# Three-layer graph network with mean, relational and attention message passing

A Trainium2 kernel in raw Bass, and a series of changes to it. Each change is traced through the code, then its result is given.

The kernel sorts 200000 edges by destination and by source into 1616 tiles of 128, and runs three graph layers over 6250 nodes held as 49 blocks of 128. Each phase is one or more blocks of per-engine programs. The edge loops run 101 iterations over two slots of eight tiles: the sync engine loads edge words, GpSimd gathers node rows, the vector engine builds one-hot matrices, the tensor engine multiplies them into PSUM, and the vector engine adds the sums into `acc`. The mean and projection phases work through the 49 blocks in seven rounds of seven. Everything is ordered by counting semaphores, and an initial increment on some of them lets the first round pass its waits.

## The inputs

The reference program's inputs, by name, type and shape:

~~~text
x: float32 [6250, 128]
src: int32 [200000]
dst: int32 [200000]
edge_attr_16: float32 [200000, 16]
edge_type_8: int32 [200000]
L0_gnn_W_l: float32 [128, 128]
L0_gnn_b_l: float32 [128]
L0_gnn_W_r: float32 [128, 128]
L1_gnn_coeff: float32 [8, 2]
L1_gnn_W: float32 [3, 128, 128]
L1_gnn_h_bias: float32 [128]
L1_gnn_loop_weight: float32 [128, 128]
L2_gnn_Wq: float32 [128, 128]
L2_gnn_bq: float32 [128]
L2_gnn_Wk: float32 [128, 128]
L2_gnn_bk: float32 [128]
L2_gnn_Wv: float32 [128, 128]
L2_gnn_bv: float32 [128]
L2_gnn_We: float32 [16, 128]
L2_gnn_Wskip: float32 [128, 128]
L2_gnn_bskip: float32 [128]
L2_gnn_Wbeta: float32 [384, 1]
~~~

## The kernel

This version passes the check below. Parts that the changes do not touch are left out, as marked.

~~~python
import concourse.bass as bass
from concourse import mybir
from concourse.alu_op_type import AluOpType as ALU
from contextlib import ExitStack
F32 = mybir.dt.float32
I32 = mybir.dt.int32
U16 = mybir.dt.uint16
BF16 = mybir.dt.bfloat16
F16 = mybir.dt.float16
ACT = mybir.ActivationFunctionType
AX = mybir.AxisListType
ENGINE = mybir.EngineType
P = 128
N, D, E = 6250, 128, 200000
NB = -(-N // P)
NT = N - (NB - 1) * P
HEADS, HC, ED = 4, 32, 16
RELS, BASES = 8, 2
EP, EC = 125, 1600
NBIN = NB + 1
G = 8
TILES = -(-(E // P + NB) // (2 * G)) * 2 * G
GROUPS = TILES // G
ITERS = GROUPS // 2
WD = 4
WS = 3 + ED
QE = HEADS * ED
QW = D + QE + HEADS
SC = 16
CQ = EC // 4
LB = 7
GAP = 256
LN_EPS = 1e-5
class Chain:
    def __init__(self, eng, sem):
        self.eng, self.sem, self.n = eng, sem, 0
    def link(self, ins):
        ins.then_inc(self.sem, 1)
        self.n += 1
        self.eng.wait_ge(self.sem, self.n)
def wide(stat, rows=NB):
    return stat.unsqueeze(2).to_broadcast([P, rows, D])
# ... lines 43 to 81 left out
def build(nc, x_in, src_in, dst_in, ea_in, et_in, wl_in, bl_in, wr_in, coeff_in, w1_in, hb_in, loop_in,
          wq_in, bq_in, wk_in, bk_in, wv_in, bv_in, we_in, wskip_in, bskip_in, wbeta_in, out):
    h_tab = nc.dram_tensor("h_tab", (NB * P, D), F32).ap()
    kv_tab = nc.dram_tensor("kv_tab", (NB * P, 2 * D), F32).ap()
    by_dst = nc.dram_tensor("by_dst", (TILES * P, WD), I32).ap()
    by_src = nc.dram_tensor("by_src", (TILES * P, WS), I32).ap()
    with ExitStack() as keep:
        def sb(name, shape, dt=F32, where=keep):
            return where.enter_context(nc.sbuf_tensor(name, list(shape), dt))
# ... lines 91 to 128 left out
def sort_phase(nc, x_in, src_in, dst_in, et_in, coeff_in, x, h, tmp, stat, ident, place, before,
               blk_dst, blk_src, eps, edge, h_tab, by_dst, by_src):
    dst_i, srcf, dstf, row_src = edge
    with ExitStack() as own:
        sb = lambda name, shape, dt=F32: own.enter_context(nc.sbuf_tensor(name, list(shape), dt))
        sem = lambda name: own.enter_context(nc.semaphore(name))
# ... lines 135 to 161 left out
        banks = [own.enter_context(nc.psum_tensor(f"sort_ps{s}", [P, 4, 512], F32)) for s in range(2)]
# ... lines 163 to 177 left out
        ZD, ZS = TILES * WD, TILES * WS
        with nc.Block() as block:
# ... lines 180 to 231 left out
            def _(act):
                act.wait_ge(sorted_dst, 1)
                def copies(i, s, at):
                    nc.scalar.activation(rows[:, s, :], row_dst[:, bass.ds(at, SC)], ACT.Copy)
                    nc.scalar.activation(words[:, s, :, 0:1], src_i[:, bass.ds(at, SC)].unsqueeze(2), ACT.Copy)
                    return nc.scalar.activation(words[:].bitcast(F32)[:, s, :, 1:WD], wordf[:, bass.ds(at, SC), :], ACT.Copy)
                norm_scalar(nc, act, stat, eps, var_ready, root_ready)
                stage_scalar(act, copies, staged, sent, 0, EC // (2 * SC))
            @block.vector
            def _(dve):
                ch = Chain(dve, steps)
                for s in range(2):
                    dve.nop(nofuse=True).then_inc(oh_used[s], 1)
                    dve.nop(nofuse=True).then_inc(slot_used[s], 1)
                nc.vector.memset(x[:, NB - 1, :], 0.0).then_inc(x_padded, 1)
                nc.vector.memset(zero, 0).then_inc(zero_ready, 1)
                dve.wait_ge(idx_loaded, 32)
                dve.wait_ge(consts, 1)
                nc.vector.tensor_copy(dstf[:], dst_i[:])
                def sort(turn, key, place_out, row_out, blk):
                    ch.link(nc.vector.tensor_scalar(int_a[0:EP, :], key[:], 7, None, ALU.logical_shift_right))
                    ch.link(nc.vector.tensor_scalar(int_b[0:EP, :], key[:], P - 1, None, ALU.bitwise_and))
                    ch.link(nc.vector.tensor_copy(binf[:], int_a[0:EP, :]))
                    ch.link(nc.vector.tensor_scalar(place_out, int_b[0:EP, :].unsqueeze(2), 1.0, None, ALU.add))
                    half = NBIN // 2
                    with dve.Fori(0, half) as i:
                        for s in range(2):
                            dve.wait_ge(oh_used[s], i + (turn * 2 * half + 1))
                            nc.vector.tensor_scalar(onehot[s][:], binf[:], bins[0:EP, bass.ds(2 * i + s, 1)], None,
                                                    ALU.is_equal).then_inc(oh_ready[s], 1)
                    dve.wait_ge(cnt_ready, turn + 1)
                    ch.link(nc.vector.tensor_copy(cnt[:].rearrange("p (c q) -> p c q", c=4), banks[0][:, :, 0:CQ]))
# ... lines 264 to 267 left out
                    ch.link(nc.vector.tensor_scalar(tint[:, 1:2], tint[:, 0:1], 7, None, ALU.logical_shift_right))
                    nc.vector.tensor_copy(tcol[:, 0:1], tint[:, 1:2]).then_inc(tiles_ready, 1)
                    dve.wait_ge(base_ready, turn + 1)
                    ch.link(nc.vector.tensor_copy(tcol[:, 1:2], banks[1][:, 0, 0:1]))
                    nc.vector.tensor_scalar(reached[:], tile_no[:], tcol[:, 1:2], None, ALU.is_ge).then_inc(reached_ready, 1)
                    ch.link(nc.vector.tensor_scalar(tcol[:, 2:3], tcol[:, 1:2], float(P), None, ALU.mult))
                    ch.link(nc.vector.tensor_scalar(int_a[:], cnt[:], tcol[:, 2:3], None, ALU.add))
# ... lines 275 to 279 left out
                    with dve.Fori(0, half) as i:
                        for s in range(2):
                            dve.wait_ge(slot_used[s], i + (turn * half + 1))
                            nc.vector.tensor_scalar(sel[s][:], ones[:, 0:EP], hilo[:, bass.ds(2 * i + s, 1)], None, ALU.mult)
                            nc.vector.tensor_scalar(onehot[s][:], binf[:], bins[0:EP, bass.ds(2 * i + s, 1)], None,
                                                    ALU.is_equal).then_inc(oh_ready[s], 1)
                        for s in range(2):
                            dve.wait_ge(oh_used[s], i + (turn * 2 * half + half + 2))
                            if s:
                                dve.wait_ge(slot_used[0], i + (turn * half + 2))
                            else:
                                dve.wait_ge(slot_used[1], i + (turn * half + 1))
                            dve.nop(nofuse=True)
                            nc.vector.copy_predicated(pos[0:EP, :].rearrange("p (c q) -> p c q", c=4),
                                                      onehot[s][:].bitcast(U16).rearrange("p (c q) -> p c q", c=4),
                                                      banks[s][0:EP, :, 0:CQ]).then_inc(slot_used[s], 1)
                    dve.wait_ge(slot_used[1], (turn + 1) * half + 1)
                    a, b = int_a[0:EP, :], int_b[0:EP, :]
                    c = int_p[0:EP, :]
# ... lines 299 to 314 left out
                sort(0, dst_i, wordf[:, :, 0:1], row_dst, blk_dst)
                nc.vector.memset(tcol[:, 0:1], 0.0).then_inc(sorted_dst, 1)
                dve.wait_ge(x_loaded, 32)
                dve.wait_ge(zeroed, 16 * (-(-ZD // (NB * D)) + -(-ZS // (NB * D))))
                norm_vector(nc, dve, ch, stat, x, h, tmp, var_ready, root_ready)
                nc.vector.memset(tcol[:, 0:1], 0.0).then_inc(h_ready, 1)
                sort(1, src_i, srcf[:].unsqueeze(2), row_src, blk_src)
            @block.tensor
            def _(pe):
                pe.wait_ge(consts, 1)
                half = NBIN // 2
                for turn in range(2):
                    if turn:
                        pe.wait_ge(slot_used[1], turn * half + 1)
                        pe.wait_ge(slot_used[0], turn * half + 1)
                    for c in range(4):
                        nc.tensor.matmul(banks[0][:, c, 0:CQ], twice[:, 0:P], zeros16[:], start=True, stop=False)
                    with pe.Fori(0, half) as i:
                        for s in range(2):
                            pe.wait_ge(oh_ready[s], i + turn * 2 * half + 1)
                            pe.nop(nofuse=True)
                            for c in range(4):
                                last = nc.tensor.matmul(banks[0][:, c, 0:CQ], twice[0:EP, bass.ds((P - s) - i * 2, P)],
                                                        onehot[s][:, c * CQ:(c + 1) * CQ], start=False, stop=False)
                            last.then_inc(oh_used[s], 1)
                    for c in range(4):
                        last = nc.tensor.matmul(banks[0][:, c, 0:CQ], twice[:, 0:P], zeros16[:], start=False, stop=True)
                    last.then_inc(cnt_ready, 1)
                    pe.wait_ge(tiles_ready, turn + 1)
                    nc.tensor.matmul(banks[1][:, 0, 0:1], lower[:], tcol[:, 0:1], start=True, stop=True).then_inc(base_ready, 1)
                    pe.wait_ge(reached_ready, turn + 1)
                    for c in range(4):
# ... lines 347 to 351 left out
                    with pe.Fori(0, half) as i:
                        for s in range(2):
                            pe.wait_ge(oh_ready[s], i + turn * 2 * half + half + 1)
                            pe.wait_ge(slot_used[s], i + (turn * half + 1))
                            for c in range(4):
                                cut = slice(c * CQ, (c + 1) * CQ)
                                nc.tensor.matmul(banks[s][0:EP, c, 0:CQ], before[0:EP, 0:EP], onehot[s][:, cut], start=True, stop=False)
                                last = nc.tensor.matmul(banks[s][0:EP, c, 0:CQ], sel[s][:], start[:, cut], start=False, stop=True)
                            last.then_inc(oh_used[s], 1)
def load_group(sp, table, words, g, ready):
    rows = table.rearrange("(g r) w -> g (r w)", r=P * G)
# ... lines 363 to 371 left out
def sum_phase(nc, tag, acc, cols, place, blk, sorted_edges, width, table):
    T2 = 2 * G
    with ExitStack() as own:
        sb = lambda name, shape, dt=F32: own.enter_context(nc.sbuf_tensor(f"{tag}_{name}", list(shape), dt))
        sem = lambda name: own.enter_context(nc.semaphore(f"{tag}_{name}"))
# ... lines 377 to 379 left out
        sums = [own.enter_context(nc.psum_tensor(f"{tag}_sums{s}", [P, G, GAP], F32)) for s in range(2)]
# ... lines 381 to 384 left out
        with nc.Block() as block:
            @block.sync
            def _(sp):
                with sp.Fori(0, ITERS) as i:
                    for s in range(2):
                        sp.wait_ge(summed, i * T2 + (s * G + G))
                        load_group(sp, sorted_edges, words[s], 2 * i + s, words_ready[s])
            @block.gpsimd
            def _(pool):
                with pool.Fori(0, ITERS) as i:
                    for s in range(2):
                        pool.wait_ge(words_ready[s], i * 16 + 16)
                        pool.wait_ge(summed, i * T2 + (s * G + G))
                        pool.nop(nofuse=True)
                        gather_group(pool, table, words[s], rows[s], D, rows_ready[s])
            @block.vector
            def _(dve):
                if cols > D:
                    for s in range(2):
                        nc.vector.memset(rows[s][:, :, D:cols], 1.0)
                nc.vector.memset(acc[:], 0.0).then_inc(added, T2)
                dve.nop(nofuse=True).then_inc(summed, T2)
                with dve.Fori(0, ITERS) as i:
                    for s in range(2):
                        dve.wait_ge(words_ready[s], i * 16 + 16)
                        one_hot(nc, onehot[s][:], place, words[s][:].bitcast(F32)[:, :, at:at + 1], G).then_inc(oh_ready, 1)
                        blocks = blocks_of(nc, ENGINE.DVE, blk, i * T2 + s * G, G)
                        for j in range(G):
                            if j % 2 == 0:
                                dve.wait_ge(summed, i * T2 + (s * G + j + 2 + T2))
                            dve.wait_ge(added, i * T2 + (s * G + j + T2))
                            a = acc[:, bass.ds(blocks[j], 1), :]
                            nc.vector.tensor_tensor(a, a, sums[s][:, j:j + 1, 0:cols], ALU.add).then_inc(added, 1)
            @block.tensor
            def _(pe):
                with pe.Fori(0, ITERS) as i:
                    for s in range(2):
                        pe.wait_ge(oh_ready, i * 2 + (s + 1))
                        pe.wait_ge(rows_ready[s], i * (16 * G) + 16 * G)
                        for j in range(G):
                            if j % 2 == 0:
                                pe.wait_ge(added, i * T2 + (s * G + j + 2))
                            nc.tensor.matmul(sums[s][:, j, 0:cols], onehot[s][:, j, :], rows[s][:, j, :],
                                             start=True, stop=True).then_inc(summed, 1)
def mean_phase(nc, acc, x, h, tmp, stat, ident, eps, wl_in, bl_in, wr_in, h_tab, edge, ea_in, by_src):
    dst_i, srcf, dstf, row_src = edge
    with ExitStack() as own:
        sb = lambda name, shape, dt=F32: own.enter_context(nc.sbuf_tensor(f"l0n_{name}", list(shape), dt))
        sem = lambda name: own.enter_context(nc.semaphore(f"l0n_{name}"))
        ps = lambda name: own.enter_context(nc.psum_tensor(f"l0n_{name}", [P, LB + 1, P], F32))
# ... lines 435 to 450 left out
        with nc.Block() as block:
# ... lines 452 to 473 left out
            def _(pool):
                scatter_pool(nc, pool, by_src, rows, words, staged, sent)
            @block.scalar
            def _(act):
                wf = words[:].bitcast(F32)
                def copies(i, s, at):
                    act.wait_ge(attr_ready[s], i * 16 + 16)
                    nc.scalar.activation(rows[:, s, :], row_src[:, bass.ds(at, SC)], ACT.Copy)
                    nc.scalar.activation(words[:, s, :, 0:1], dst_i[:, bass.ds(at, SC)].unsqueeze(2), ACT.Copy)
                    nc.scalar.activation(wf[:, s, :, 1:2], dstf[:, bass.ds(at, SC)].unsqueeze(2), ACT.Copy)
                    nc.scalar.activation(wf[:, s, :, 2:3], srcf[:, bass.ds(at, SC)].unsqueeze(2), ACT.Copy)
                    return nc.scalar.activation(wf[:, s, :, 3:WS], attr[s][:], ACT.Copy)
                stage_scalar(act, copies, staged, sent, 0, rounds // 2)
                norm_scalar(nc, act, stat, eps, var_ready, root_ready)
                stage_scalar(act, copies, staged, sent, rounds // 2, rounds)
            @block.vector
            def _(dve):
                ch = Chain(dve, steps)
                ch.link(nc.vector.tensor_scalar(stat[:, 0, :].unsqueeze(2), acc[:, :, D:D + 1], 1.0, None, ALU.max))
                ch.link(nc.vector.reciprocal(stat[:, 1, :], stat[:, 0, :]))
                dve.nop(nofuse=True).then_inc(turned, 1)
                dve.wait_ge(wT_ready, 1)
                nc.vector.tensor_copy(wT[:], ps_o[:, 0:2, :]).then_inc(wT_copied, 1)
                dve.wait_ge(w_loaded, 48)
                ch.link(nc.vector.tensor_tensor(x[:], x[:], bias[:].unsqueeze(1).to_broadcast([P, NB, D]), ALU.add))
                with dve.Fori(0, NB // LB) as i:
                    here = bass.ds(i * LB, LB)
                    dve.wait_ge(turned, i + 1)
                    nc.vector.tensor_tensor(a7[:], acc[:, here, 0:D], stat[:, 1, here].unsqueeze(2).to_broadcast([P, LB, D]), ALU.mult)
                    nc.vector.tensor_copy(h7[:], h[:, here, :]).then_inc(taken, 1)
                    dve.wait_ge(turned, i + 2)
                    nc.vector.tensor_copy(aT[:], ps_a[:, 0:LB, :])
                    nc.vector.tensor_copy(hT[:], ps_h[:, 0:LB, :]).then_inc(copied, 1)
                    dve.wait_ge(product, i + 1)
                    nc.vector.tensor_tensor(x[:, here, :], x[:, here, :], ps_o[:, 0:LB, :], ALU.add).then_inc(summed, 1)
                dve.wait_ge(summed, NB // LB)
                norm_vector(nc, dve, ch, stat, x, h, tmp, var_ready, root_ready)
                nc.vector.memset(stat[:, 0, 0:1], 0.0).then_inc(h_ready, 1)
            @block.tensor
            def _(pe):
                pe.wait_ge(w_loaded, 48)
                for k in range(2):
                    last = nc.tensor.transpose(ps_o[:, k, :], w_raw[:, k, :], ident[:])
                last.then_inc(wT_ready, 1)
                pe.wait_ge(wT_copied, 1)
                pe.nop(nofuse=True)
                with pe.Fori(0, NB // LB) as i:
                    pe.wait_ge(taken, i + 1)
                    for src, dst in ((a7, ps_a), (h7, ps_h)):
                        for j in range(LB):
                            last = nc.tensor.transpose(dst[:, j, :], src[:, j, :], ident[:])
                    last.then_inc(turned, 1)
                    pe.wait_ge(copied, i + 1)
                    for j in range(LB):
                        nc.tensor.matmul(ps_o[:, j, :], aT[:, j, :], wT[:, 0, :], start=True, stop=False)
                        last = nc.tensor.matmul(ps_o[:, j, :], hT[:, j, :], wT[:, 1, :], start=False, stop=True)
                    last.then_inc(product, 1)
def relation_phase(nc, acc, place, before, blk_dst, blk_src, by_dst, by_src, h_tab, rep):
    T2 = 2 * G
    with ExitStack() as own:
        sb = lambda name, shape, dt=F32: own.enter_context(nc.sbuf_tensor(f"l1_{name}", list(shape), dt))
        sem = lambda name: own.enter_context(nc.semaphore(f"l1_{name}"))
        ps = lambda name, shape: own.enter_context(nc.psum_tensor(f"l1_{name}", shape, F32))
# ... lines 537 to 553 left out
        with nc.Block() as block:
            @block.sync
            def _(sp):
                with sp.Fori(0, ITERS) as i:
                    for s in range(2):
                        sp.wait_ge(added, i * T2 + (s * G + G))
                        load_group(sp, by_dst, words_d[s], 2 * i + s, dready[s])
                        sp.wait_ge(kept, i * (2 * T2) + (2 * s * G + 2 * G))
                        load_group(sp, by_src, words_s[s], 2 * i + s, sready[s])
            @block.gpsimd
            def _(pool):
                with pool.Fori(0, ITERS) as i:
                    for s in range(2):
                        pool.wait_ge(dready[s], i * 16 + 16)
                        pool.wait_ge(scaled, i * T2 + (s * G + G))
                        pool.nop(nofuse=True)
                        gather_group(pool, h_tab, words_d[s], rows[s], D, rows_ready[s])
            @block.scalar
            def _(act):
                with act.Fori(0, ITERS) as i:
                    for s in range(2):
                        act.wait_ge(rows_ready[s], i * (16 * G) + 16 * G)
                        act.wait_ge(summed, i * T2 + (s * G + G))
                        for j in range(G):
                            for b in range(BASES):
                                last = nc.scalar.activation(msg[:, j, b * D:(b + 1) * D], rows[s][:, j, :], ACT.Copy,
                                                            scale=words_d[s][:].bitcast(F32)[:, j, 2 + b:3 + b])
                            last.then_inc(scaled, 1)
            @block.vector
            def _(dve):
                nc.vector.memset(rep[:], 0.0).then_inc(cleared, 1)
                nc.vector.memset(unseen[:], 1.0).then_inc(kept, 2 * T2)
                nc.vector.memset(acc[:], 0.0).then_inc(added, T2)
                dve.nop(nofuse=True).then_inc(scaled, T2)
                dve.nop(nofuse=True).then_inc(summed, G)
                dve.wait_ge(cleared, 1)
                with dve.Fori(0, ITERS) as i:
                    for s in range(2):
                        blocks_d = blocks_of(nc, ENGINE.DVE, blk_dst, i * T2 + s * G, G)
                        blocks_s = blocks_of(nc, ENGINE.DVE, blk_src, i * T2 + s * G, G)
                        dve.wait_ge(sready[s], i * 16 + 16)
                        one_hot(nc, onehot_s[:], place, words_s[s][:].bitcast(F32)[:, :, 2:3], G).then_inc(ohs_ready, 1)
                        dve.wait_ge(dready[s], i * 16 + 16)
                        one_hot(nc, onehot[:], place, words_d[s][:].bitcast(F32)[:, :, 1:2], G).then_inc(oh_ready, 1)
                        for q in range(2):
                            cut = slice(q * G // 2, (q + 1) * G // 2)
                            dve.wait_ge(ranked, i * 4 + 2 * s + q + 1)
                            nc.vector.scalar_tensor_tensor(first[:, cut, :], rank[:, cut, :], 0.0, onehot_s[:, cut, :],
                                                           ALU.is_equal, ALU.mult).then_inc(firsts, 1)
                        for j in range(G):
                            t = i * T2 + (s * G + j)
                            r = rep[:, bass.ds(blocks_s[j], 1), :]
                            u = unseen[:, bass.ds(blocks_s[j], 1), :].rearrange("p a o -> p (a o)")
                            if j == 0:
                                dve.wait_ge(picked, i * 2 + s + 1)
                            dve.wait_ge(kept, t * 2 + 2 * T2)
                            nc.vector.scalar_tensor_tensor(r, pick[:, j:j + 1, 0:WS - 1], u, r, ALU.mult, ALU.add).then_inc(kept, 1)
                            if j % 2 == 0:
                                dve.wait_ge(summed, t + (2 + G))
                            dve.wait_ge(added, t + T2)
                            a = acc[:, bass.ds(blocks_d[j], 1), :]
                            nc.vector.tensor_tensor(a, a, sums[:, j:j + 1, :], ALU.add).then_inc(added, 1)
                            dve.wait_ge(kept, t * 2 + (2 * T2 + 1))
                            nc.vector.scalar_tensor_tensor(u, pick[:, j, 1:2], 0.0, u, ALU.is_equal, ALU.mult).then_inc(kept, 1)
            @block.tensor
            def _(pe):
                with pe.Fori(0, ITERS) as i:
                    for s in range(2):
                        pe.wait_ge(ohs_ready, i * 2 + s + 1)
                        for j in range(G):
                            last = nc.tensor.matmul(rank[:, j, :], before[:], onehot_s[:, j, :], start=True, stop=True)
                            if j % (G // 2) == G // 2 - 1:
                                last.then_inc(ranked, 1)
                        for j in range(G):
                            if j % (G // 2) == 0:
                                pe.wait_ge(firsts, i * 4 + 2 * s + j // (G // 2) + 1)
                            last = nc.tensor.matmul(pick[:, j, 0:WS - 1], first[:, j, :], words_s[s][:].bitcast(F32)[:, j, 1:WS],
                                                    start=True, stop=True)
                        last.then_inc(picked, 1)
                        pe.wait_ge(oh_ready, i * 2 + s + 1)
                        for j in range(G):
                            if j % 2 == 0:
                                pe.wait_ge(added, i * T2 + (s * G + j + 2 + G))
                            pe.wait_ge(scaled, i * T2 + (s * G + j + 1 + T2))
                            nc.tensor.matmul(sums[:, j, :], onehot[:, j, :], msg[:, j, :], start=True, stop=True).then_inc(summed, 1)
def project_phase(nc, acc, x, h, tmp, stat, ident, eps, w1_in, hb_in, loop_in, wq_in, bq_in, wk_in, bk_in,
                  wv_in, bv_in, we_in, wskip_in, bskip_in, kv_tab, qtab, skip):
    QS = D + QE + D
    with ExitStack() as own:
        sb = lambda name, shape, dt=F32: own.enter_context(nc.sbuf_tensor(f"l2p_{name}", list(shape), dt))
        sem = lambda name: own.enter_context(nc.semaphore(f"l2p_{name}"))
# ... lines 645 to 663 left out
        LOADS = 14
        R = NB // LB
        def first_half():
            with ExitStack() as mem:
                ps_i = [mem.enter_context(nc.psum_tensor(f"l2p_ps_i{k}", [P, LB + 1, P], F32)) for k in range(3)]
                ps_o = mem.enter_context(nc.psum_tensor("l2p_ps_o", [P, LB + 1, P], F32))
                with nc.Block() as block:
                    @block.sync
                    def _(sp):
                        def load(to, of):
                            sp.dma_start(to, of).then_inc(loaded, 16)
                        for k in range(3):
                            load(w1[:, k, :], w1_in[k])
                        load(w1[:, 3, :], loop_in)
                        load(bias1[:], hb_in.unsqueeze(0).to_broadcast([P, D]))
                        load(wqs[:, 0:D], wq_in)
                        load(wqs[:, D + QE:QS], wskip_in)
                        load(wkv[:, 0:D], wk_in)
                        load(wkv[:, D:2 * D], wv_in)
                        load(we[:], we_in)
                        load(bqs[:, 0:D], bq_in.unsqueeze(0).to_broadcast([P, D]))
                        load(bqs[:, D + QE:QS], bskip_in.unsqueeze(0).to_broadcast([P, D]))
                        load(bkv[:, 0:D], bk_in.unsqueeze(0).to_broadcast([P, D]))
                        load(bkv[:, D:2 * D], bv_in.unsqueeze(0).to_broadcast([P, D]))
                        load(bq_col[:], bq_in.unsqueeze(1))
                    @block.scalar
                    def _(act):
                        with act.Fori(0, R) as i:
                            here = bass.ds(i * LB, LB)
                            act.wait_ge(turned, i + 1)
                            nc.scalar.activation(in7[:, 0], h[:, here, :], ACT.Copy)
                            nc.scalar.activation(in7[:, 1], acc[:, here, 0:D], ACT.Copy)
                            nc.scalar.activation(in7[:, 2], acc[:, here, D:2 * D], ACT.Copy).then_inc(taken, 1)
                        norm_scalar(nc, act, stat, eps, var_ready, root_ready)
                    @block.vector
                    def _(dve):
                        ch = Chain(dve, steps)
                        dve.nop(nofuse=True).then_inc(turned, 1)
                        dve.wait_ge(loaded, 16 * (LOADS + 1))
                        ch.link(nc.vector.tensor_tensor(w1[:, 0, :], w1[:, 0, :], w1[:, 3, :], ALU.add))
                        ch.link(nc.vector.memset(we_heads[:], 0.0))
                        nc.vector.tensor_copy(bq_wide[:], bq_col[:].to_broadcast([P, P]))
                        dve.wait_ge(wT, 1)
                        nc.vector.tensor_copy(wqT[:], ps_o[:, 0, :])
                        for k in range(HEADS):
                            part = slice(k * HC, (k + 1) * HC)
                            last = nc.vector.tensor_copy(we_heads[part, k * ED:(k + 1) * ED], ps_o[part, 4, 0:ED])
# ... lines 711 to 715 left out
                        with dve.Fori(0, R) as i:
                            here = bass.ds(i * LB, LB)
                            dve.wait_ge(turned, i + 2)
                            for k in range(3):
                                last = nc.vector.tensor_copy(inT[:, k], ps_i[k][:, 0:LB, :])
                            last.then_inc(copied, 1)
                            dve.wait_ge(product, i + 1)
                            nc.vector.tensor_tensor(x[:, here, :], x[:, here, :], ps_o[:, 0:LB, :], ALU.add).then_inc(summed, 1)
                        dve.wait_ge(summed, R)
                        norm_vector(nc, dve, ch, stat, x, h, tmp, var_ready, root_ready)
                    @block.tensor
                    def _(pe):
                        pe.wait_ge(loaded, 16 * (LOADS + 1))
                        nc.tensor.transpose(ps_o[:, 0, :], wqs[:, 0:D], ident[:])
                        nc.tensor.transpose(ps_o[:, 4, 0:ED], we[:], ident[0:ED, 0:ED]).then_inc(wT, 1)
                        pe.wait_ge(wT_copied, 1)
                        nc.tensor.matmul(ps_o[:, 0, 0:QE], wqT[:], we_heads[:], start=True, stop=True)
                        nc.tensor.matmul(ps_o[:, 4, 0:QE], bq_wide[:], we_heads[:], start=True, stop=True).then_inc(wqe, 1)
                        pe.wait_ge(ready, 1)
                        pe.nop(nofuse=True)
                        with pe.Fori(0, R) as i:
                            pe.wait_ge(taken, i + 1)
                            for k in range(3):
                                for j in range(LB):
                                    last = nc.tensor.transpose(ps_i[k][:, j, :], in7[:, k, j, :], ident[:])
                            last.then_inc(turned, 1)
                            pe.wait_ge(copied, i + 1)
                            for j in range(LB):
                                for k in range(3):
                                    last = nc.tensor.matmul(ps_o[:, j, :], inT[:, k, j, :], w1[:, k, :], start=(k == 0), stop=(k == 2))
                            last.then_inc(product, 1)
        def second_half():
            with ExitStack() as mem:
                ps_t = mem.enter_context(nc.psum_tensor("l2p_ps_t", [P, LB + 1, P], F32))
                ps_qs = [mem.enter_context(nc.psum_tensor(f"l2p_qs{k}", [P, 512], F32)) for k in range(3)]
                ps_kv = [mem.enter_context(nc.psum_tensor(f"l2p_kv{k}", [P, 512], F32)) for k in range(3)]
                with nc.Block() as block:
                    @block.sync
                    def _(sp):
                        rows = kv_tab.rearrange("(r b p) c -> r p b c", b=LB, p=P)
                        with sp.Fori(0, R) as i:
                            sp.wait_ge(kv_read, i * LB + (LB + 1))
                            sp.dma_start(rows[bass.ds(i, 1)].rearrange("a p b c -> (a p) b c"), acc[:, bass.ds(i * LB, LB), :]).then_inc(kv_stored, 16)
                        sp.wait_ge(kv_stored, 16 * R)
                    @block.scalar
                    def _(act):
                        for n in (turned2, kv_ready, kv_read):
                            act.nop(nofuse=True).then_inc(n, 1)
                        with act.Fori(0, R) as i:
                            act.wait_ge(turned2, i + 1)
                            nc.scalar.activation(h7[:], h[:, bass.ds(i * LB, LB), :], ACT.Copy).then_inc(taken2, 1)
                            act.wait_ge(turned2, i + 2)
                            act.wait_ge(kv_ready, i * LB + 1)
                            nc.scalar.activation(hT[:], ps_t[:, 0:LB, :], ACT.Copy).then_inc(copied2, 1)
                    @block.vector
                    def _(dve):
                        with dve.Fori(0, R) as i:
                            for j in range(LB):
                                b = bass.ds(i * LB + j, 1)
                                dve.wait_ge(qs_ready, i * LB + j + 1)
                                qs = ps_qs[j % 3][:].unsqueeze(1)
                                nc.vector.tensor_tensor(qtab[:, b, 0:D + QE], qs[:, :, 0:D + QE], bqs[:, 0:D + QE].unsqueeze(1), ALU.add)
                                nc.vector.tensor_tensor(skip[:, b, :], qs[:, :, D + QE:QS], bqs[:, D + QE:QS].unsqueeze(1), ALU.add).then_inc(qs_read, 1)
                                dve.wait_ge(kv_ready, i * LB + (j + 2))
                                nc.vector.tensor_tensor(acc[:, b, :], ps_kv[j % 3][:, 0:2 * D].unsqueeze(1), bkv[:].unsqueeze(1), ALU.add).then_inc(kv_read, 1)
                    @block.tensor
                    def _(pe):
                        with pe.Fori(0, R) as i:
                            pe.wait_ge(taken2, i + 1)
                            for j in range(LB):
                                last = nc.tensor.transpose(ps_t[:, j, :], h7[:, j, :], ident[:])
                            last.then_inc(turned2, 1)
                            pe.wait_ge(copied2, i + 1)
                            for j in range(LB):
                                if j < 3:
                                    pe.wait_ge(kv_read, i * LB + 1)
                                else:
                                    pe.wait_ge(kv_read, i * LB + (j - 1))
                                nc.tensor.matmul(ps_qs[j % 3][:, 0:QS], hT[:, j, :], wqs[:], start=True, stop=True).then_inc(qs_ready, 1)
                                nc.tensor.matmul(ps_kv[j % 3][:, 0:2 * D], hT[:, j, :], wkv[:], start=True, stop=True).then_inc(kv_ready, 1)
        first_half()
        second_half()
def guard_phase(nc, acc, qtab, tmp, rep, kv_tab):
    with ExitStack() as own:
        sb = lambda name, shape, dt=F32: own.enter_context(nc.sbuf_tensor(f"l2g_{name}", list(shape), dt))
        sem = lambda name: own.enter_context(nc.semaphore(f"l2g_{name}"))
# ... lines 802 to 806 left out
            def _(pool):
                pool.wait_ge(idx_ready, 1)
                pool.nop(nofuse=True)
                for b in range(NB):
                    pool.indirect_dma_start(acc[:, b, :], None, kv_tab, bass.IndirectOffsetOnAxis(ap=idx[:, b, :], axis=0)
                                            ).then_inc(rows_ready, 16)
            @block.vector
            def _(dve):
                ch = Chain(dve, steps)
                nc.vector.tensor_copy(idx[:], rep[:, :, 0:1]).then_inc(idx_ready, 1)
                by_head = tmp[:, :, 0:QE].rearrange("p b (n e) -> p b n e", n=HEADS)
                for k in range(HEADS):
                    last = nc.vector.tensor_tensor(by_head[:, :, k, :], qtab[:, :, D + k * ED:D + (k + 1) * ED], rep[:, :, 2:WS - 1], ALU.mult)
                ch.link(last)
                ch.link(nc.vector.tensor_reduce(part[:, 0], by_head, AX.X, ALU.add))
                dve.wait_ge(rows_ready, 16 * NB)
                ch.link(nc.vector.tensor_tensor(tmp[:], qtab[:, :, 0:D], acc[:, :, 0:D], ALU.mult))
                ch.link(nc.vector.tensor_reduce(part[:, 1], tmp[:].rearrange("p b (n c) -> p b n c", n=HEADS), AX.X, ALU.add))
                ch.link(nc.vector.tensor_tensor(qtab[:, :, D + QE:QW], part[:, 0], part[:, 1], ALU.add))
def attend_phase(nc, acc, qtab, h, ident, place, blk, by_src, kv_tab):
    T2, Q = 2 * G, G // 2
    SCALE = HC ** -0.5
    C = D + HEADS
    with ExitStack() as own:
        sb = lambda name, shape, dt=F32: own.enter_context(nc.sbuf_tensor(f"l2_{name}", list(shape), dt))
        sem = lambda name: own.enter_context(nc.semaphore(f"l2_{name}"))
        ps = lambda name, shape: own.enter_context(nc.psum_tensor(f"l2_{name}", shape, F32))
# ... lines 834 to 852 left out
        HALVES = 2 * GROUPS
# ... lines 854 to 865 left out
        with nc.Block() as block:
            @block.sync
            def _(sp):
                for s in range(2):
                    load_group(sp, by_src, words[s], s, words_ready[s])
                with sp.Fori(1, ITERS) as i:
                    for s in range(2):
                        sp.wait_ge(scored, i * 4 + (2 * s - 2))
                        load_group(sp, by_src, words[s], 2 * i + s, words_ready[s])
            @block.gpsimd
            def _(pool):
                for s in range(2):
                    pool.wait_ge(words_ready[s], 16)
                    pool.nop(nofuse=True)
                    gather_group(pool, kv_tab, words[s], kv[s], 2 * D, kv_ready[s])
                with pool.Fori(1, ITERS) as i:
                    for s in range(2):
                        pool.wait_ge(words_ready[s], i * 16 + 16)
                        pool.wait_ge(msg_ready, i * 4 + (2 * s - 2))
                        pool.nop(nofuse=True)
                        gather_group(pool, kv_tab, words[s], kv[s], 2 * D, kv_ready[s])
            @block.scalar
            def _(act):
                def flip_copy(i, n):
                    act.wait_ge(flipped, 4 * i + (n + 1))
                    nc.scalar.activation(turned[n % 2], ps_t[n % 2][:], ACT.Copy).then_inc(flip_copied, 1)
                def step(i, n):
                    if not last_of(i, n, 1):
                        flip_copy(i, n + 1)
                    q = n % 2
                    act.wait_ge(scored, 4 * i + (n + 1))
                    nc.scalar.activation(msg[q][:, :, D:C], score[q][:, 1], ACT.Exp, scale=SCALE).then_inc(exped, 1)
                flip_copy(0, 0)
                steps_of(act, step)
            @block.vector
            def _(dve):
                nc.vector.memset(acc, 0.0).then_inc(added, G)
                def one_hots(i, n):
                    s, q = half(n)
                    cut = slice(q * Q, (q + 1) * Q)
                    if q == 0:
                        dve.wait_ge(words_ready[s], (i + n // 4) * 16 + 16)
                    one_hot(nc, onehot[s][:, cut, :], place, words[s][:].bitcast(F32)[:, cut, 2:3], Q).then_inc(oh_ready, 1)
                def add(i, n, e, blocks):
                    if e % 2 == 0:
                        dve.wait_ge(summed, i * T2 + (n * Q + e + 2))
                    dve.wait_ge(added, i * T2 + (n * Q + e + G))
                    a = acc[:, bass.ds(blocks[e], 1), :]
                    nc.vector.tensor_tensor(a, a, ps_s[:, e:e + 1, 0:C], ALU.add).then_inc(added, 1)
# ... lines 915 to 979 left out
def beta_phase(nc, acc, skip, x, h, tmp, stat, eps, wbeta_in, h_tab):
    with ExitStack() as own:
        sb = lambda name, shape, dt=F32: own.enter_context(nc.sbuf_tensor(f"l2b_{name}", list(shape), dt))
        sem = lambda name: own.enter_context(nc.semaphore(f"l2b_{name}"))
# ... lines 984 to 992 left out
            def _(sp):
                sp.dma_start(wb[:].rearrange("p k d -> p (k d)"),
                             wbeta_in.rearrange("k o -> (k o)").unsqueeze(0).to_broadcast([P, 3 * D])).then_inc(loaded, 16)
                sp.wait_ge(h_ready, 1)
                sp.dma_start(h_tab.rearrange("(b p) d -> p b d", p=P), h[:]).then_inc(h_stored, 16)
                sp.wait_ge(h_stored, 16)
            @block.scalar
            def _(act):
                act.wait_ge(z_ready, 1)
                nc.scalar.activation(z[:, 1, :], z[:, 0, :], ACT.Exp, scale=-1.0).then_inc(e_ready, 1)
                norm_scalar(nc, act, stat, eps, var_ready, root_ready)
# ... lines 1004 to 1028 left out
def final_phase(nc, acc, x, out):
    with nc.semaphore("last_sum") as done, nc.semaphore("out_stored") as stored:
        with nc.Block() as block:
            @block.vector
            def _(dve):
                nc.vector.tensor_tensor(x[:], x[:], acc, ALU.add).then_inc(done, 1)
            @block.sync
            def _(sp):
                sp.wait_ge(done, 1)
                sp.dma_start(out[0:(NB - 1) * P, :].rearrange("(b p) d -> p b d", p=P), x[:, 0:NB - 1, :]).then_inc(stored, 16)
                sp.dma_start(out[(NB - 1) * P:N, :], x[0:NT, NB - 1, :]).then_inc(stored, 16)
                sp.wait_ge(stored, 32)
_INS = ["x", "src", "dst", "edge_attr_16", "edge_type_8", "L0_gnn_W_l", "L0_gnn_b_l", "L0_gnn_W_r", "L1_gnn_coeff",
        "L1_gnn_W", "L1_gnn_h_bias", "L1_gnn_loop_weight", "L2_gnn_Wq", "L2_gnn_bq", "L2_gnn_Wk", "L2_gnn_bk",
        "L2_gnn_Wv", "L2_gnn_bv", "L2_gnn_We", "L2_gnn_Wskip", "L2_gnn_bskip", "L2_gnn_Wbeta"]
def kernel(**inputs):
# ... lines 1045 to 1050 left out
    for name in _INS:
        a = _np.ascontiguousarray(inputs[name])
        arrays[f"in_{name}"] = a
        args.append(nc.dram_tensor(f"in_{name}", a.shape, _mybir.dt.from_np(a.dtype), kind="ExternalInput").ap())
    args.append(nc.dram_tensor("out_x", (N, D), _mybir.dt.float32, kind="ExternalOutput").ap())
# ... lines 1056 to 1059 left out
~~~

## The check

Each version is built for the chip and then run in the instruction-level simulator with its race detector on. The run must end, and the outputs must be finite and agree with the reference within bounds. A version can fail by a data race (a PSUM bank conflict among them), a semaphore race, a deadlock, NaN or inf, wrong values, a read of memory that it has not written, or a refusal by the build. The simulator fills memory that was never written with NaN and refuses most reads of bytes that still belong to an earlier tile.

## Change 1, to the kernel above

~~~diff
--- before.py
+++ after.py
@@ -241,8 +241,8 @@
             def _(dve):
                 ch = Chain(dve, steps)
                 for s in range(2):
-                    dve.nop(nofuse=True).then_inc(oh_used[s], 1)
-                    dve.nop(nofuse=True).then_inc(slot_used[s], 1)
+                    nc.vector.memset(tcol[:, 0:1], 0.0).then_inc(oh_used[s], 1)
+                    nc.vector.memset(tcol[:, 1:2], 0.0).then_inc(slot_used[s], 1)
                 nc.vector.memset(x[:, NB - 1, :], 0.0).then_inc(x_padded, 1)
                 nc.vector.memset(zero, 0).then_inc(zero_ready, 1)
                 dve.wait_ge(idx_loaded, 32)
@@ -403,7 +403,7 @@
                     for s in range(2):
                         nc.vector.memset(rows[s][:, :, D:cols], 1.0)
                 nc.vector.memset(acc[:], 0.0).then_inc(added, T2)
-                dve.nop(nofuse=True).then_inc(summed, T2)
+                nc.vector.memset(onehot[0][:, 0, 0:1], 0.0).then_inc(summed, T2)
                 with dve.Fori(0, ITERS) as i:
                     for s in range(2):
                         dve.wait_ge(words_ready[s], i * 16 + 16)
@@ -491,7 +491,7 @@
                 ch = Chain(dve, steps)
                 ch.link(nc.vector.tensor_scalar(stat[:, 0, :].unsqueeze(2), acc[:, :, D:D + 1], 1.0, None, ALU.max))
                 ch.link(nc.vector.reciprocal(stat[:, 1, :], stat[:, 0, :]))
-                dve.nop(nofuse=True).then_inc(turned, 1)
+                nc.vector.memset(stat[:, 2, 0:1], 0.0).then_inc(turned, 1)
                 dve.wait_ge(wT_ready, 1)
                 nc.vector.tensor_copy(wT[:], ps_o[:, 0:2, :]).then_inc(wT_copied, 1)
                 dve.wait_ge(w_loaded, 48)
@@ -584,8 +584,8 @@
                 nc.vector.memset(rep[:], 0.0).then_inc(cleared, 1)
                 nc.vector.memset(unseen[:], 1.0).then_inc(kept, 2 * T2)
                 nc.vector.memset(acc[:], 0.0).then_inc(added, T2)
-                dve.nop(nofuse=True).then_inc(scaled, T2)
-                dve.nop(nofuse=True).then_inc(summed, G)
+                nc.vector.memset(first[:, 0, 0:1], 0.0).then_inc(scaled, T2)
+                nc.vector.memset(first[:, 0, 0:1], 0.0).then_inc(summed, G)
                 dve.wait_ge(cleared, 1)
                 with dve.Fori(0, ITERS) as i:
                     for s in range(2):
@@ -698,7 +698,7 @@
                     @block.vector
                     def _(dve):
                         ch = Chain(dve, steps)
-                        dve.nop(nofuse=True).then_inc(turned, 1)
+                        nc.vector.memset(stat[:, 2, 0:1], 0.0).then_inc(turned, 1)
                         dve.wait_ge(loaded, 16 * (LOADS + 1))
                         ch.link(nc.vector.tensor_tensor(w1[:, 0, :], w1[:, 0, :], w1[:, 3, :], ALU.add))
                         ch.link(nc.vector.memset(we_heads[:], 0.0))
@@ -760,7 +760,7 @@
                     @block.scalar
                     def _(act):
                         for n in (turned2, kv_ready, kv_read):
-                            act.nop(nofuse=True).then_inc(n, 1)
+                            nc.scalar.activation(h7[:, 0, 0:1], stat[:, 0, 0:1], ACT.Copy).then_inc(n, 1)
                         with act.Fori(0, R) as i:
                             act.wait_ge(turned2, i + 1)
                             nc.scalar.activation(h7[:], h[:, bass.ds(i * LB, LB), :], ACT.Copy).then_inc(taken2, 1)
~~~

The change replaces each `nop` that primes a semaphore in six blocks with a one-column `memset` or, in `second_half`, an `ACT.Copy` of `stat[:, 0, 0:1]`, with equal increments. Two things are to be checked: whether the writes to `first`, `tcol`, `onehot[0]`, `h7` and `stat[:, 2, 0:1]` are ordered against every other access of those bytes, and whether `stat[:, 0, 0:1]` is written before it is read.

`tcol` gets four writes at the head of the vector program in `sort_phase`: for `s` = 0 column 0 with `oh_used[0]` and column 1 with `slot_used[0]`, then for `s` = 1 both columns again with `oh_used[1]` and `slot_used[1]`. The next wait in that program is `dve.wait_ge(idx_loaded, 32)`, behind all four. The Trainium skill's VectorE page says that the gap between two vector instructions is not a data-visibility fence. Nothing therefore orders the second write of column 0 after the first, which is a write-after-write race. Every write stores 0.0, so a chip would hold the same bytes; it is the detector's rule that breaks.

The pair on `first[:, 0, 0:1]` and the three writes of `h7[:, 0, 0:1]` are also unordered. They come later, because `relation_phase` loads `by_dst`, which `sort_phase` builds, and `second_half` projects for layer 2.

`stat[:, 0, 0:1]` is written before it is read: the layer 0 phase fills all of `stat[:, 0, :]` by `tensor_scalar`. The version fails on `tcol`.

Verdict: it fails with a data race.

Result: the version failed with a data race.

~~~text
RaceCondition: Single-core race (core 0)
WRITE(tcol) without proper synchronization with prior op WRITE(tcol) which is DVE instruction #1, but this WRITE is only synchronized with DVE instructions through #0.
Prior Instruction I-291 : DVE Memset out=[dt.float32@tcol_set:[[3, 128], [1, 1]]] mode=Const constant=0  update:S[onehot_used0]++1
Current Instruction I-293 : DVE Memset out=[dt.float32@tcol_set:[[3, 128], [1, 1]]] mode=Const constant=0  update:S[onehot_used1]++1
~~~

## Change 2, to the kernel above

~~~diff
--- before.py
+++ after.py
@@ -584,8 +584,8 @@
                 nc.vector.memset(rep[:], 0.0).then_inc(cleared, 1)
                 nc.vector.memset(unseen[:], 1.0).then_inc(kept, 2 * T2)
                 nc.vector.memset(acc[:], 0.0).then_inc(added, T2)
-                dve.nop(nofuse=True).then_inc(scaled, T2)
-                dve.nop(nofuse=True).then_inc(summed, G)
+                nc.vector.memset(first[:, 0, 0:1], 0.0).then_inc(scaled, T2)
+                nc.vector.memset(first[:, 0, 0:1], 0.0).then_inc(summed, G)
                 dve.wait_ge(cleared, 1)
                 with dve.Fori(0, ITERS) as i:
                     for s in range(2):
~~~

The change replaces the two `nop` instructions that prime `scaled` and `summed` in `relation_phase` with two memsets of `first[:, 0, 0:1]`, keeping increments `T2` and `G`. Two things are to be checked: whether the two writes to one column of `first` are ordered against each other and against its later writes and PE reads, and whether `scaled` and `summed` still reach every threshold their waiters expect.

The vector program now writes `first[:, 0, 0:1]` twice in consecutive lines, the first adding `T2` = 16 to `scaled` and the second adding `G` = 8 to `summed`. The next wait, `dve.wait_ge(cleared, 1)`, stands after both and watches the memset of `rep`. The later write of `first[:, cut, :]` is behind a wait on `ranked`, and the PE reads are behind `firsts`, but neither wait lies between the two memsets. A vector instruction may start before its predecessor's write is known to have landed, so the second write is unordered against the first: a write-after-write race. Both store 0.0, so a chip would keep the same bytes; only the detector's rule is broken.

The counts do hold. `scaled` receives 16 + 101 × 16 = 1632, and the last PE threshold is 1600 + (8 + 7 + 1 + 16) = 1632. `summed` receives 8 + 1616 = 1624, and the last vector threshold, at `t` = 1614, is 1614 + 10 = 1624. The failure is the unordered pair on `first`.

Verdict: it fails with a data race.

Result: the version failed with a data race.

~~~text
RaceCondition: Single-core race (core 0)
WRITE(l1_first) without proper synchronization with prior op WRITE(l1_first) which is DVE instruction #2370, but this WRITE is only synchronized with DVE instructions through #2366.
Prior Instruction I-1828 : DVE Memset out=[dt.float32@l1_first_set:[[1024, 128], [1, 1]]] mode=Const constant=0  update:S[l1_scaled]+=16
Current Instruction I-1829 : DVE Memset out=[dt.float32@l1_first_set:[[1024, 128], [1, 1]]] mode=Const constant=0  update:S[l1_summed]+=8
~~~

## Change 3, to the kernel above

~~~diff
--- before.py
+++ after.py
@@ -403,7 +403,7 @@
                     for s in range(2):
                         nc.vector.memset(rows[s][:, :, D:cols], 1.0)
                 nc.vector.memset(acc[:], 0.0).then_inc(added, T2)
-                dve.nop(nofuse=True).then_inc(summed, T2)
+                nc.vector.memset(onehot[0][:, 0, 0:1], 0.0).then_inc(summed, T2)
                 with dve.Fori(0, ITERS) as i:
                     for s in range(2):
                         dve.wait_ge(words_ready[s], i * 16 + 16)
@@ -491,7 +491,7 @@
                 ch = Chain(dve, steps)
                 ch.link(nc.vector.tensor_scalar(stat[:, 0, :].unsqueeze(2), acc[:, :, D:D + 1], 1.0, None, ALU.max))
                 ch.link(nc.vector.reciprocal(stat[:, 1, :], stat[:, 0, :]))
-                dve.nop(nofuse=True).then_inc(turned, 1)
+                nc.vector.memset(stat[:, 2, 0:1], 0.0).then_inc(turned, 1)
                 dve.wait_ge(wT_ready, 1)
                 nc.vector.tensor_copy(wT[:], ps_o[:, 0:2, :]).then_inc(wT_copied, 1)
                 dve.wait_ge(w_loaded, 48)
@@ -760,7 +760,7 @@
                     @block.scalar
                     def _(act):
                         for n in (turned2, kv_ready, kv_read):
-                            act.nop(nofuse=True).then_inc(n, 1)
+                            nc.scalar.activation(h7[:, 0, 0:1], stat[:, 0, 0:1], ACT.Copy).then_inc(n, 1)
                         with act.Fori(0, R) as i:
                             act.wait_ge(turned2, i + 1)
                             nc.scalar.activation(h7[:], h[:, bass.ds(i * LB, LB), :], ACT.Copy).then_inc(taken2, 1)
~~~

The change replaces the priming `nop` instructions in `sum_phase`, `mean_phase` and `second_half` with memsets of `onehot[0]` and `stat[:, 2, 0:1]` and with three activations into `h7[:, 0, 0:1]`. Two things are to be checked: whether the three activations are ordered before the full write of `h7` and its PE reads, and whether the `onehot[0]` and `stat` columns hold no value still needed.

In `second_half` the loop `for n in (turned2, kv_ready, kv_read):` now issues three activations, each copying `stat[:, 0, 0:1]` into `h7[:, 0, 0:1]`. Each adds 1 to a different semaphore, and the loop body has no wait. The Trainium skill's ScalarE page says that back-to-back ACTIVATEs overlap by about 93 ns, so the start of the second does not show that the first has finished. The second write of the column is unordered against the first, which is a race, although this pair stores one value and either order leaves the same bytes.

There is a further fault. `act.wait_ge(turned2, i + 1)` at `i` = 0 covers only the first activation, so the full write of `h7[:]` is unordered against the other two; it comes after the pair in the same program. The PE reads wait for `taken2` from that full write.

In `sum_phase`, `one_hot` rewrites `onehot[s][:]` before the PE passes `oh_ready`. In `mean_phase` the loop reads `stat[:, 1, here]`, while the memset is in row 2. The version fails on `h7`.

Verdict: it fails with a data race.

Result: the version failed with a data race.

~~~text
RaceCondition: Single-core race (core 0)
WRITE(l2p_h7) without proper synchronization with prior op WRITE(l2p_h7) which is Activation instruction #4057, but this WRITE is only synchronized with Activation instructions through #4056.
Prior Instruction I-2861 : ACT Activation out=[dt.float32@l2p_h7_set:[[896, 128], [1, 1]]] in=[dt.float32@stat_set:[[196, 128], [1, 1]], 0, 1, 0] func=ActivationFunctionType.Copy  update:S[l2p_turned2]++1
Current Instruction I-2862 : ACT Activation out=[dt.float32@l2p_h7_set:[[896, 128], [1, 1]]] in=[dt.float32@stat_set:[[196, 128], [1, 1]], 0, 1, 0] func=ActivationFunctionType.Copy  update:S[l2p_kv_ready]++1
~~~

## Change 4, to the kernel above

~~~diff
--- before.py
+++ after.py
@@ -698,7 +698,7 @@
                     @block.vector
                     def _(dve):
                         ch = Chain(dve, steps)
-                        dve.nop(nofuse=True).then_inc(turned, 1)
+                        nc.vector.memset(stat[:, 2, 0:1], 0.0).then_inc(turned, 1)
                         dve.wait_ge(loaded, 16 * (LOADS + 1))
                         ch.link(nc.vector.tensor_tensor(w1[:, 0, :], w1[:, 0, :], w1[:, 3, :], ALU.add))
                         ch.link(nc.vector.memset(we_heads[:], 0.0))
~~~

The change replaces the vector `nop` that gives `turned` its first increment in `first_half` of `project_phase` with a `memset` of `stat[:, 2, 0:1]`. Two things are to be checked: whether that write is ordered against every use of `stat` in `norm_vector` and `norm_scalar`, and whether `turned` still reaches each threshold that the scalar and vector loops wait for.

The memset stands first in the vector program of `first_half` and adds 1 to `turned`. The PE's `last.then_inc(turned, 1)` sits behind `pe.wait_ge(taken, i + 1)`, and `taken` is raised in the scalar loop behind `act.wait_ge(turned, i + 1)`. At `i` = 0 that scalar wait, for 1, can be met only by the memset completing. `norm_scalar` follows this loop in the scalar program. `norm_vector` follows `dve.wait_ge(turned, i + 2)`, whose first threshold of 2 needs the memset and one PE round. Both calls therefore come after the write. The calls in `mean_phase` come before it: `relation_phase` runs between, and its vector program waits for its own `added` and, through `summed` and `scaled`, for the scalar engine. They normalise `x`, whose sums are complete only at `dve.wait_ge(summed, R)`, so no statistic of that `x` can stand in the column earlier.

`R` is 49 // 7 = 7. `turned` receives 1 from the memset and 7 from the PE, 8 in all. The scalar thresholds run from 1 to 7 and the vector thresholds from 2 to 8. No wait precedes the memset in its program, so its increment cannot be part of a circle. Every threshold is reached.

Verdict: it passes the check.

Result: the version passed the check.
